# A change to a kernel

A Trainium2 kernel in raw Bass. Each change is traced through the code before it is run; then its result is given, and at the end why.

## The inputs

The reference program's inputs, by name, type and shape:

~~~text
L0_attn_x: float32 [2, 2048, 256]
L0_attn_W_attn: float32 [256, 768]
L0_attn_b_attn: float32 [768]
L0_attn_W_proj: float32 [256, 256]
L0_attn_b_proj: float32 [256]
L0_attn_omega: float32 [16, 128]
L0_ffn_Wg: float32 [4, 256]
L0_ffn_bg: float32 [4]
L0_ffn_Wi: float32 [1024, 256]
L0_ffn_Wo: float32 [256, 1024]
L0_ffn_A: float32 [4, 4, 256]
L0_ffn_B: float32 [4, 1024, 4]
L0_c: float32 [2, 256]
L0_wmod: float32 [256, 1536]
~~~

## The kernel

This version passes the check below. Parts that the changes do not touch are left out, as marked.

~~~python
from contextlib import ExitStack
import concourse.bass as bass
from concourse import mybir
P = 128
B, SEQ, C = 2, 2048, 256
H, DH, M = 16, 16, 128
F, E, R = 1024, 4, 4
T = 512
NT = T // P
KT = C // P
FT = F // P
NB = B * SEQ // T
BLOCKS_PER_ROW = SEQ // T
PAIRS = H // 2
GROUP = 4
GROUPS = H // GROUP
VA = P // GROUP
PAIR_ROWS = 2 * DH
XROWS = 3 * PAIR_ROWS + 4
LORA = E * R
LROWS = 96
LOGIT_ROW = 96
EPS_LN = 1e-5
EPS_DEN = 1e-6 * M
Q_SCALE = DH ** -0.5
TILES = 6
PAD = -3.0e38
AHEAD = {0: 1, 1: 1, 2: 2, 3: 1, 5: 1, 6: 1, 7: 1, 8: 1, 9: 2, 10: 1}
assert sum(AHEAD.values()) == 2 * TILES
QK_MOVES = (slice(0, 2), slice(2, 3), slice(3, 4))
ATTN_LOADS = 8
LATE_LOADS = 5 + E
ALU = mybir.AluOpType
ACT = mybir.ActivationFunctionType
AX = mybir.AxisListType
F32 = mybir.dt.float32
F32R = mybir.dt.float32r
CONSTS = {"ident": P, "causal": P, "headsum": VA, "prio": E}
class Signal:
    def __init__(self, sem, per):
        self.sem, self.per = sem, per
    def at(self, n, c):
        return n * self.per + c
def wait(eng, signal, n, c):
    eng.wait_ge(signal.sem, signal.at(n, c))
def build(nc, x, w_attn, b_attn, w_proj, b_proj, omega, wg, bg, wi, wo, lora_a, lora_b, cond, wmod,
          consts, norm_rows, out, parts_out, norms_out):
    ctx = ExitStack()
    with ctx:
        def sb(name, shape, dt=F32):
            return ctx.enter_context(nc.sbuf_tensor(name, shape, dt))
        def sig(name, per=0):
            return Signal(ctx.enter_context(nc.semaphore(name)), per)
        const = sb("const", [P, sum(CONSTS.values())])
        at, cols = 0, {}
# ... lines 56 to 64 left out
        lora_w = sb("lora_w", [LROWS, F], F32R)
        omega_x = sb("omega_x", [XROWS, 2 * M], F32R)
        om_r, om_l = sb("om_r", [DH, M], F32R), sb("om_l", [DH, M], F32R)
        nrow_r = sb("nrow_r", [4, 2 * M], F32R)
        qk_bias = sb("qk_bias", [P, 4])
        v_bias = sb("v_bias", [P, C])
# ... lines 71 to 78 left out
        cT, sT = sb("cT", [P, KT, B]), sb("sT", [P, KT, B])
        tok = sb("tok", [P, NT, C])
        xr = sb("xr", [P, NT, C])
        stats, mv = sb("stats", [P, NT, 6]), sb("mv", [P, NT, 2])
        var_eps, rstd = sb("var_eps", [P, NT]), sb("rstd", [P, NT])
        neg_mean, shift = sb("neg_mean", [P, NT]), sb("shift", [P, NT])
        h_r, h_l = sb("h_r", [P, KT, T], F32R), sb("h_l", [P, KT, T], F32R)
        qk_r, qk_l = sb("qk_r", [P, 4, T], F32R), sb("qk_l", [P, 4, T], F32R)
        norm_r, norm_l = sb("norm_r", [P, T], F32R), sb("norm_l", [P, T], F32R)
        xq = sb("xq", [XROWS, 2, PAIRS, T], F32R)
        v_ones = sb("v_ones", [P, NT, H, VA])
        phq = sb("phq", [P, 2, GROUP, T])
        phkT = sb("phkT", [P, 2, 2, T])
        am_phk = sb("am_phk", [P, 3, GROUP, T])
        am = am_phk[:, 0]
        prod_sb = sb("prod_sb", [P, NT, 2, P])
        s_sb = sb("s_sb", [P, NT, P])
        oT_sb = s_sb
        state = sb("state", [P, 2, GROUPS, P])
# ... lines 98 to 104 left out
        wsum, w1 = sb("wsum", [P, NT]), sb("w1", [P, NT])
        qk_sq = phq[:, 0]
        g, rho = phq[:, 1], am[:, 3]
        yT = phkT[:, 0]
        y = tg[:].rearrange("p b (t c) -> p (b t) c", t=2)
        g_r, g_l, low = qk_r[:, 0:3], qk_l[:, 0:3], qk_r[0:LROWS, 3]
        r2, lg = am[:, 0:2], am[:, 2]
        h_f = am_phk[:, 1, 0:2]
        flat = lambda ap: ap.rearrange("p a t -> p (a t)")
        wmod_raw = [[flat(phq[:, 0])[:, 2 * k * C:2 * (k + 1) * C] for k in range(KT)],
                    [flat(phq[:, 1])[:, 4 * k * C:4 * (k + 1) * C] for k in range(KT)]]
        wa_raw = [flat(phkT[:, k])[:, 0:3 * C] for k in range(KT)]
        wi_raw = [flat(am_phk[:, 2, 2 * k:2 * k + 2]) for k in range(2)]
        wo_raw = [flat(am[:, 2 * k:2 * k + 2]) for k in range(KT)]
# ... lines 119 to 126 left out
        def bank(name):
            return ctx.enter_context(nc.psum_tensor(name, [P, 512], F32))
        ring = [bank(f"ring{i}") for i in range(4)]
        pa = [bank("pa0"), bank("pa1")]
        prod = ctx.enter_context(nc.psum_tensor("prod", [P, NT, 2, P], F32))
# ... lines 132 to 134 left out
        score_bank = lambda q, a: (pa if q else pb)[a]
        proj_bank = lambda tile: pb[tile % 2] if tile < 2 * TILES else ring[tile % 4]
        ld_cond, ld_x, ld_const = sig("ld_cond"), sig("ld_x"), sig("ld_const")
        ld_mod = [sig("ld_mod0"), sig("ld_mod1")]
        ld_attn, ld_late, ld_low = sig("ld_attn"), sig("ld_late"), sig("ld_low")
        om_parts, om_moved = sig("om_parts"), sig("om_moved")
        set_const, set_silu, set_wa, set_mod = (sig("set_" + x) for x in ("const", "silu", "wa", "mod"))
        set_gate = [sig("set_ga"), sig("set_gb")]
        set_act, mods_ps, gates_ps, set_pool = sig("set_act"), sig("mods_ps"), sig("gates_ps"), sig("set_pool")
        wp_done = sig("wp_done")
        bias_gated = sig("bias_gated")
        late_pe, late_vec, late_act = sig("late_pe"), sig("late_vec"), sig("late_act")
        x_loaded, tok_free = sig("x_loaded", 16), sig("tok_free", 1)
        ln1_vec, ln1_pool, hn_ready = sig("ln1_vec", 10), sig("ln1_pool", 2), sig("hn_ready", 4)
        hT_ps, hT_r, hT_parts = sig("hT_ps", 2), sig("hT_r", 4), sig("hT_parts", 2)
        qk_ps, sq_ready = sig("qk_ps", 4), sig("sq_ready", 4)
        qk_split = sig("qk_split", 4)
        norm_mm, norm_full, norm_split = sig("norm_mm", 1), sig("norm_full", 1), sig("norm_split", 1)
        qk_out = [sig(name, 2 * 16) for name in ("q_out", "k0_out", "k1_out")]
        norm_out = sig("norm_out", 2 * 16)
        moved, moved_late = sig("moved", 10 * 16), sig("moved_late", 3 * 16)
        v_ps, v_done = sig("v_ps", 2), sig("v_done", 2)
        proj_ps, exp_done = sig("proj_ps", PAIRS * TILES), sig("exp_done", PAIRS * TILES)
        a_ps, am_done = sig("a_ps", H), sig("am_done", H)
        prod_ps, d_ps = sig("prod_ps", GROUPS), sig("d_ps", GROUPS)
        copied = [sig("copied0", GROUPS), sig("copied1", GROUPS)]
        s_step, read_ps = sig("s_step", (NT + 1) * GROUPS), sig("read_ps", GROUPS)
        oT_added, o_ps, y_step = sig("oT_added", GROUPS), sig("o_ps", GROUPS), sig("y_step", 3 * GROUPS)
        mod2_set, mod1_set, mod2c_set = sig("mod2_set", 1), sig("mod1_set", 1), sig("mod2c_set", 1)
        yT_ps, yT_done, prj_ps = sig("yT_ps", 2), sig("yT_done", 2), sig("prj_ps", 2)
# ... lines 165 to 179 left out
        out_rows = out.rearrange("b (n t p) c -> (b n) p t c", p=P, t=NT)
        def block_rows(rows, n):
            return rows[n] if isinstance(n, int) else rows[bass.ds(n, 1)].rearrange("o p t c -> p (o t) c")
        def over_tiles(row, k):
            return row.rearrange("p (o w) -> p o w", o=1).broadcast_to([P, k, row.shape[1]])
        def last_bc(ap, k):
            return ap.broadcast_to([ap.shape[0], ap.shape[1], k])
        block = ctx.enter_context(nc.Block())
        @block.sync
        def _(sp):
            def move(dst, src):
                return sp.dma_start(dst.bitcast(F32), src.bitcast(F32))
            def load(signal, *pairs):
                for dst, src in pairs:
                    sp.dma_start(dst, src, allow_slow_non_contiguous=True).then_inc(signal.sem, 16)
            row_bc = lambda ap, w: ap.rearrange("(o c) -> o c", o=1).broadcast_to([P, w])
            load(ld_cond, *((cT[:, k, :], cond[:, k * P:(k + 1) * P].rearrange("b p -> p b")) for k in range(KT)))
            load(ld_x, (tok[:], x_rows[0]))
            load(ld_const, (const[:], consts))
            for half, w in enumerate((slice(0, 2 * C), slice(2 * C, 6 * C))):
                load(ld_mod[half], *((wmod_raw[half][k], wmod[k * P:(k + 1) * P, w]) for k in range(KT)))
            load(ld_attn, (om_f, omega), (nrow_f, norm_rows),
# ... lines 202 to 210 left out
            assert len(late) == LATE_LOADS
            for dst, src in late:
                sp.dma_start(dst, src).then_inc(ld_late.sem, 16)
            sp.dma_start(xr[:], x_rows[0]).then_inc(xr_loaded.sem, 16)
            sp.wait_ge(set_pool.sem, 1)
            a_rows = lora_a.rearrange("e r d -> (e r) d")
            for q in range(3):
                sp.dma_start(low_raw[32 * q:32 * q + LORA, :], a_rows).then_inc(ld_low.sem, 16)
            sp.dma_start(low_raw[LOGIT_ROW:LOGIT_ROW + E, :], wg).then_inc(ld_low.sem, 16)
            sp.wait_ge(om_parts.sem, 4)
            for a in range(2):
                for k, part in enumerate((om_r, om_l, om_r)):
                    row = k * PAIR_ROWS + a * DH
                    move(omega_x[row:row + DH, a * M:(a + 1) * M], part[:]).then_inc(om_moved.sem, 16)
            move(omega_x[3 * PAIR_ROWS:XROWS, :], nrow_r[:]).then_inc(om_moved.sem, 16)
            sp.sem_inc(out_done.sem, out_done.per)
            sp.sem_inc(scaled.sem, scaled.per)
            def front_moves(n):
                def send(k):
                    tiles = QK_MOVES[k]
                    wait(sp, qk_split, n, tiles.stop)
                    for part, src in enumerate((qk_r, qk_l)):
                        sp.dma_start(parts_out[part, tiles].rearrange("j p t -> p j t"),
                                     src[:, tiles, :].bitcast(F32)).then_inc(qk_out[k].sem, 16)
                def fetch(k, signal):
                    wait(sp, qk_out[k], n, 32)
                    tiles = QK_MOVES[k]
                    kind, first = tiles.start // 2, tiles.start % 2 * (PAIRS // 2)
                    pairs = slice(first, first + (tiles.stop - tiles.start) * (PAIRS // 2))
                    for copy, part in enumerate((0, 0, 1)):
                        src = parts_out[part, tiles].rearrange("j (i r) t -> r (j i) t", r=PAIR_ROWS)
                        sp.dma_start(xq[copy * PAIR_ROWS:(copy + 1) * PAIR_ROWS, kind, pairs].bitcast(F32),
                                     src).then_inc(signal.sem, 16)
                send(0)
                send(1)
                fetch(0, moved)
                send(2)
                fetch(1, moved)
                wait(sp, norm_split, n, 1)
                for part, src in enumerate((norm_r, norm_l)):
                    sp.dma_start(norms_out[part], src[:].bitcast(F32)).then_inc(norm_out.sem, 16)
                wait(sp, norm_out, n, 32)
                for part in range(2):
                    row = 3 * PAIR_ROWS + 2 * part
                    for a in range(2):
                        src = norms_out[part].rearrange("(j r) t -> r j t", r=VA)[a * GROUP:(a + 1) * GROUP]
                        sp.dma_start(xq[row + a:row + a + 1].rearrange("o k (f i) t -> o (k f) i t", f=2).bitcast(F32),
                                     src.rearrange("i j t -> j i t").rearrange("(o j) i t -> o j i t", o=1))\
                            .then_inc(moved.sem, 16)
                fetch(2, moved_late)
            def ffn_stores(n):
                dst = block_rows(out_rows, n)
                for b in range(2):
                    wait(sp, fin, n, b + 1)
                    sp.dma_start(dst[:, 2 * b:2 * b + 2, :],
                                 tg[:, b, :].rearrange("p (t c) -> p t c", t=2)).then_inc(out_done.sem, 16)
            front_moves(0)
            with sp.Fori(0, NB - 1) as i:
                wait(sp, tok_free, i, 1)
                sp.dma_start(tok[:], block_rows(x_rows, i + 1)).then_inc(x_loaded.sem, 16)
                front_moves(i + 1)
                ffn_stores(i)
                sp.dma_start(xr[:], block_rows(x_rows, i + 1)).then_inc(xr_loaded.sem, 16)
            ffn_stores(NB - 1)
            wait(sp, out_done, NB, out_done.per)
        @block.tensor
        def _(pe):
            def split3(dst, w_r, w_l, v_r, v_l, first, last, shared=False):
                pe.matmul(dst, w_r, v_r, start=first, stop=False, skip_group_check=shared)
                pe.matmul(dst, w_l, v_r, start=False, stop=False, skip_group_check=shared)
                return pe.matmul(dst, w_r, v_l, start=False, stop=last, skip_group_check=shared)
# ... lines 282 to 294 left out
            def setup_gates():
                for which, dst in ((2, pb[0]), (5, pb[1])):
                    for b in range(B):
                        for k in range(KT):
                            mm = pe.matmul(dst[:, b * C:(b + 1) * C], s_rep[:, k, b, :],
                                           wmod_raw[1][k][:, (which - 2) * C:(which - 1) * C],
                                           start=k == 0, stop=k == KT - 1)
                    mm.then_inc(gates_ps.sem, 1)
            def transpose1(n):
                wait(pe, hn_ready, n, NT)
                for k in range(KT):
                    for t in range(NT):
                        mm = pe.transpose(ring[k][:, t * P:(t + 1) * P], tok[:, t, k * P:(k + 1) * P], ident)
                    mm.then_inc(hT_ps.sem, 1)
            def qk(n, j, ks=range(KT)):
                for k in ks:
                    if j == 0:
                        wait(pe, hT_parts, n, k + 1)
                    w = slice(j * P, (j + 1) * P)
                    mm = split3(qk_bank[j][:], wa_r[:, k, w], wa_l[:, k, w], h_r[:, k, :], h_l[:, k, :],
                                k == 0, k == KT - 1)
                if KT - 1 in ks:
                    mm.then_inc(qk_ps.sem, 1)
            def norms(n):
                wait(pe, sq_ready, n, 4)
                for j in range(4):
                    mm = pe.matmul(ring[0][j * VA:(j + 1) * VA, :], headsum, qk_sq[:, j, :], start=True, stop=True)
                mm.then_inc(norm_mm.sem, 1)
            def values(n):
                for t in range(NT):
                    dst = pb[t // 2][:, t % 2 * C:(t % 2 + 1) * C]
                    tt = slice(t * P, (t + 1) * P)
                    for k in range(KT):
                        mm = split3(dst, h_r[:, k, tt], h_l[:, k, tt],
                                    wa_r[:, k, 2 * C:3 * C], wa_l[:, k, 2 * C:3 * C], k == 0, k == KT - 1)
                    if t % 2:
                        mm.then_inc(v_ps.sem, 1)
            def setup_late():
                pe.wait_ge(ld_late.sem, 16 * LATE_LOADS)
                wait(pe, norm_split, 0, 1)
                for k in range(KT):
                    for half in range(2):
                        for t in range(4):
                            mm = pe.transpose(ring[2 * k + half][:, t * P:(t + 1) * P],
                                              wi_raw[half][:, t * C + k * P:t * C + (k + 1) * P], ident)
                        mm.then_inc(late_pe.sem, 1)
                pe.wait_ge(set_mod.sem, 4)
                for gate in set_gate:
                    pe.wait_ge(gate.sem, 3)
                for q in range(4):
                    for t in range(2):
                        for k in range(KT):
                            f = (2 * q + t) * P
                            mm = pe.transpose((*pa, *pb)[q][:, (t * KT + k) * P:(t * KT + k + 1) * P],
                                              wo_raw[k][:, f:f + P], ident)
                    mm.then_inc(late_pe.sem, 1)
                pe.wait_ge(ld_low.sem, 16 * 4)
                pe.wait_ge(late_vec.sem, 1)
                for k in range(KT):
                    mm = pe.transpose(ring[0][:, k * P:(k + 1) * P], low_raw[:, k * P:(k + 1) * P], ident)
                mm.then_inc(late_pe.sem, 1)
                pe.wait_ge(set_pool.sem, 9)
                pe.wait_ge(late_vec.sem, 3)
                for half, src in enumerate((mk1, mk2)):
                    for t in range(4):
                        mm = pe.transpose(ring[1 + half][0:LROWS, t * P:(t + 1) * P], src[:, t, :], ident)
                    mm.then_inc(late_pe.sem, 1)
                pe.wait_ge(late_act.sem, 8)
                pe.wait_ge(late_vec.sem, 8)
            def features(n, p, tiles=range(TILES)):
                for k in tiles:
                    tile = p * TILES + k
                    dst = proj_bank(tile)
                    if tile == 0:
                        wait(pe, moved, n, moved.per)
                    if tile == PAIRS // 2 * TILES:
                        wait(pe, moved_late, n, moved_late.per)
                    if 2 <= tile < 2 * TILES:
                        wait(pe, exp_done, n, tile - 1)
                    if tile >= 2 * TILES + 4:
                        wait(pe, exp_done, n, tile - 3)
                    if k < 4:
                        mm = pe.matmul(dst[:], omega_x[:, k // 2 * M:(k // 2 + 1) * M], xq[:, k % 2, p, :],
                                       start=True, stop=True)
                    else:
                        for c in range(2):
                            t = (2 * (k - 4) + c) * P
                            mm = pe.matmul(dst[:, c * 2 * M:(c + 1) * 2 * M], xq[:, 1, p, t:t + P], omega_x[:],
                                           start=True, stop=True)
                    mm.then_inc(proj_ps.sem, 1)
            def scores(n, q, a):
                if q:
                    wait(pe, exp_done, n, q * TILES + 2 * a + 2)
                if q == 0:
                    wait(pe, exp_done, n, 2 * TILES)
                if q == 1:
                    wait(pe, scaled, n, 2 * a + 2)
                if q > 1:
                    wait(pe, am_done, n, 2 * (q - 1) + a + 1)
                for c in range(NT):
                    tt = slice(c * P, (c + 1) * P)
                    mm = pe.matmul(score_bank(q, a)[:, tt], phkT[:, q % 2, a, tt],
                                   phq[:, q // 2 % 2, 2 * (q % 2) + a, tt], start=True, stop=True)
                mm.then_inc(a_ps.sem, 1)
            def products(n, gr):
# ... lines 400 to 403 left out
                wait(pe, am_done, n, GROUP * (gr + 1))
                wait(pe, exp_done, n, 2 * TILES * (gr + 1))
                for j in range(GROUP):
                    rows = slice(j * VA, (j + 1) * VA)
                    for c in range(NT):
                        both = am_phk[:, 0:2 + gr % 2:1 + gr % 2, j, c * P:(c + 1) * P]
                        mm = pe.matmul(prod[rows, c], v_ones[:, c, GROUP * gr + j, :], both, start=True, stop=True)
                mm.then_inc(prod_ps.sem, 1)
            def state_transpose(n, gr):
                for c in range(NT):
                    if c % 2 == 0:
                        wait(pe, copied[c // 2], n, gr + 1)
                    mm = pe.transpose(prod[:, c, 1, :], prod_sb[:, c, 1, :], ident)
                mm.then_inc(d_ps.sem, 1)
            def state_reads(n, gr):
                wait(pe, s_step, n, (NT + 1) * (gr + 1))
                for j in range(GROUP):
                    rows = slice(j * VA, (j + 1) * VA)
                    for c in range(NT):
                        mm = pe.matmul(prod[rows, c, 1, :], s_sb[:, c, rows], phq[:, gr % 2, j, c * P:(c + 1) * P],
                                       start=True, stop=True)
                mm.then_inc(read_ps.sem, 1)
            def out_transpose(n, gr):
                wait(pe, oT_added, n, gr + 1)
                for c in range(NT):
                    mm = pe.transpose(prod[:, c, 0, :], oT_sb[:, c, :], ident)
                mm.then_inc(o_ps.sem, 1)
            def attend(n, front_next):
                scores(n, 0, 0)
                scores(n, 0, 1)
                features(n, 2, range(4))
                scores(n, 1, 0)
                features(n, 2, range(4, TILES))
                scores(n, 1, 1)
                features(n, 3, range(4))
                for gr in range(GROUPS):
                    more = gr + 1 < GROUPS
                    q = 2 * gr + 2
                    products(n, gr)
                    if q + 1 < PAIRS:
                        features(n, q + 1, range(4, TILES))
                    if more:
                        scores(n, q, 0)
                    elif front_next:
                        qk(n + 1, 0, [0])
                        qk(n + 1, 1, [0])
                    state_transpose(n, gr)
                    if more:
                        scores(n, q, 1)
                        scores(n, q + 1, 0)
                    elif front_next:
                        qk(n + 1, 0, [1])
                        qk(n + 1, 1, [1])
                        qk(n + 1, 2, [0])
                    state_reads(n, gr)
                    if q + 2 < PAIRS:
                        features(n, q + 2, range(4))
                    elif more:
                        scores(n, q + 1, 1)
                    elif front_next:
                        qk(n + 1, 2, [1])
                    out_transpose(n, gr)
                    if q + 2 < PAIRS:
                        features(n, q + 2, range(4, TILES))
                        scores(n, q + 1, 1)
                        features(n, q + 3, range(4))
                    elif more and front_next:
                        wait(pe, exp_done, n, PAIRS * TILES)
                        transpose1(n + 1)
            def y_transpose(n):
                wait(pe, y_step, n, 3 * GROUPS)
                for k in range(KT):
                    for t in range(NT):
                        mm = pe.transpose(ring[k][:, t * P:(t + 1) * P], y[:, t, k * P:(k + 1) * P], ident)
                    mm.then_inc(yT_ps.sem, 1)
# ... lines 479 to 491 left out
            def base(n, f, ks=range(KT)):
                if f >= 4:
                    wait(pe, r2_done, n, f - 3)
                w = slice(f * P, (f + 1) * P)
                for k in ks:
                    if f == 0:
                        wait(pe, h2_parts, n, k + 1)
                    split3(z_bank[f % 4][:], wi_r[:, k, w], wi_l[:, k, w], h_r[:, k, :], h_l[:, k, :], k == 0, False)
# ... lines 500 to 525 left out
            def masks(n):
                for src, need, dst in ((mk1, 18, pa[1]), (mk2, 21, pa[0])):
                    wait(pe, rt, n, need)
                    for t in range(NT):
                        mm = pe.transpose(dst[0:LROWS, t * P:(t + 1) * P], src[:, t, :], ident)
                    mm.then_inc(mask_ps.sem, 1)
            def ratio(n):
                for t in range(NT):
                    mm = pe.transpose(pa[1][:, t * P:(t + 1) * P], r2[:, 0, t * P:(t + 1) * P], ident)
                mm.then_inc(rho_ps.sem, 1)
            def experts(n, front_next):
# ... lines 537 to 539 left out
                for f in range(FT + 3):
# ... lines 541 to 558 left out
                    if front_next:
                        for _ in range(AHEAD.get(f, 0)):
                            features(n + 1, tile // TILES, [tile % TILES])
                            tile += 1
                    if f >= 3:
# ... lines 564 to 567 left out
                        for t in range(NT):
                            tt = slice(t * P, (t + 1) * P)
                            mm = split3(pa[t // 2][:, t % 2 * C:(t % 2 + 1) * C], g_r[:, k % 3, tt], g_l[:, k % 3, tt],
                                        wo_r[:, k, :], wo_l[:, k, :], k == 0 and t % 2 == 0, k == FT - 1, True)
# ... lines 572 to 580 left out
            for j in range(2, 4):
                qk(0, j)
            norms(0)
            values(0)
            wait(pe, qk_split, 0, 4)
            setup_mods(1)
            wait(pe, v_done, 0, 2)
            setup_gates()
            setup_late()
            pe.wait_ge(om_moved.sem, 16 * 7)
            pe.nop().then_inc(tok_free.sem, 1)
            pe.wait_ge(bias_gated.sem, 1)
            features(0, 0)
            features(0, 1)
            pe.wait_ge(late_act.sem, 11)
            pe.wait_ge(late_vec.sem, 10)
            pe.wait_ge(wp_done.sem, B)
            def after_attend(n, front_next):
                if front_next:
# ... lines 600 to 616 left out
        def _(act):
            def setup():
                act.wait_ge(ld_cond.sem, 16 * KT)
                act.activation(sT[:], cT[:], ACT.Exp, scale=-1.0).then_inc(set_act.sem, 1)
                act.wait_ge(ld_attn.sem, 16 * ATTN_LOADS)
                act.activation(qk_bias[:], qk_bias[:], ACT.Copy, scale=Q_SCALE).then_inc(set_act.sem, 1)
            def front_hT(n):
                wait(act, mod1_set, n, 1)
                for k in range(KT):
                    wait(act, hT_ps, n, k + 1)
                    for dst in (h_f, h_r):
                        act.activation(dst[:, k, :], ring[k][:], ACT.Identity, bias=mod1_now[:, KT + k:KT + k + 1],
                                       scale=mod1_now[:, k:k + 1]).then_inc(hT_r.sem, 1)
            def front_qk(n, j):
                wait(act, qk_ps, n, j + 1)
                act.activation(qk_r[:, j, :], qk_bank[j][:], ACT.Identity,
                               bias=qk_bias[:, j:j + 1])
                act.activation(qk_sq[:, j, :], qk_bank[j][:], ACT.Square,
                               bias=qk_bias[:, j:j + 1]).then_inc(sq_ready.sem, 1)
            def front_norm(n):
                wait(act, norm_mm, n, 1)
                act.activation(norm_r[:], ring[0][:], ACT.Copy).then_inc(norm_full.sem, 1)
            def setup_late():
                for q in range(4):
                    act.wait_ge(late_pe.sem, q + 1)
                    w = slice(q % 2 * T, (q % 2 + 1) * T)
                    act.activation(wi_r[:, q // 2, w], ring[q][:], ACT.Copy).then_inc(late_act.sem, 1)
                for q in range(4):
                    act.wait_ge(late_pe.sem, 5 + q)
                    act.activation(wo_r[:, 2 * q:2 * q + 2, :].rearrange("p t c -> p (t c)"), (*pa, *pb)[q][:],
                                   ACT.Copy).then_inc(late_act.sem, 1)
                act.wait_ge(late_pe.sem, 9)
                act.activation(low_t[:].rearrange("p k m -> p (k m)"), ring[0][:, 0:KT * P],
                               ACT.Copy).then_inc(late_act.sem, 1)
                for half in range(2):
                    act.wait_ge(late_pe.sem, 10 + half)
                    act.activation(lora_w[:, half * T:(half + 1) * T], ring[1 + half][0:LROWS, :],
                                   ACT.Copy).then_inc(late_act.sem, 1)
            def features(n, q, tiles):
                for k in tiles:
                    tile = q * TILES + k
                    wait(act, proj_ps, n, tile + 1)
                    slot = q // 2 % 2
                    if k >= 4:
                        c = 2 * (k - 4) * P
                        dst = am_phk[:, 1 + slot, 2 * (q % 2):2 * (q % 2) + 2, c:c + 2 * P]\
                            .rearrange("p a (c m) -> p c a m", c=2)
                        src = proj_bank(tile)[:].rearrange("p (c a m) -> p c a m", c=2, a=2)
                    else:
                        dst = (phq[:, slot, 2 * (q % 2) + k // 2, :], phkT[:, q % 2, k // 2, :])[k % 2]
                        src = proj_bank(tile)[:]
                    act.activation(dst, src, ACT.Exp).then_inc(exp_done.sem, 1)
            def attend(n, front_next):
                features(n, 2, range(TILES))
                for gr in range(GROUPS):
                    ahead = 2 * gr + 3
                    if ahead < PAIRS:
                        features(n, ahead, range(4))
                    wait(act, prod_ps, n, gr + 1)
                    act.activation(prod_sb[:, 0:2].rearrange("p c k m -> p (c k m)"), pb[0],
                                   ACT.Copy).then_inc(copied[0].sem, 1)
                    if ahead < PAIRS:
                        features(n, ahead, range(4, TILES))
                    if ahead + 1 < PAIRS:
                        features(n, ahead + 1, range(TILES))
                    if front_next and gr == GROUPS - 2:
                        front_hT(n + 1)
            def y_copy(n):
                for k in range(KT):
                    wait(act, yT_ps, n, k + 1)
                    act.activation(yT[:, k, :], ring[k][:], ACT.Copy).then_inc(yT_done.sem, 1)
            def ffn(n, front_next):
# ... lines 689 to 701 left out
                if front_next:
                    for signal in qk_out:
                        wait(act, signal, n + 1, 32)
                act.activation(low, ring[2][0:LROWS, :], ACT.Copy).then_inc(low_high.sem, 1)
                wait(act, rt, n, 10)
# ... lines 707 to 751 left out
        def _(dve):
            def chain(signal):
                count = [0]
                def step(ins):
                    count[0] += 1
                    ins.then_inc(signal.sem, 1)
                    dve.wait_ge(signal.sem, count[0])
                return step
            def setup_constants():
                for tile, value in ((neg_half[:], -0.5), (state[:], 0.0),
                                    (v_ones[:, :, :, DH:VA], 1.0)):
                    dve.memset(tile, value).then_inc(set_const.sem, 1)
                dve.memset(omega_x[:].bitcast(F32), 0.0).then_inc(om_parts.sem, 1)
            def setup_silu():
                step = chain(set_silu)
                c_col, s_col = (ap[:].rearrange("p k b -> p (k b)") for ap in (cT, sT))
                dve.wait_ge(set_act.sem, 1)
                step(dve.tensor_scalar(ex[:, 0, 0:KT * B], s_col, 1.0, None, ALU.add))
                step(dve.reciprocal(exo[:, 0, 0:KT * B], ex[:, 0, 0:KT * B]))
                step(dve.tensor_tensor(s_col, c_col, exo[:, 0, 0:KT * B], ALU.mult))
                step(dve.tensor_copy(s_rep.rearrange("p k b m -> p (k b) m"),
                                     last_bc(sT[:].rearrange("p k (b o) -> p (k b) o", o=1), P)))
            mod_step = chain(set_mod)
            def setup_mods(step):
                dve.wait_ge(mods_ps.sem, step + 1)
                mods = pa[0][:, 0:8 * B].rearrange("p (m b) -> p b m", b=B)[:, :, 4 * step:4 * step + 4]
                dst = (mod1, mod2)[step][:, :, (0, 2 * C)[step]:]
                mod_step(dve.tensor_scalar(dst[:, :, 0:KT], mods[:, :, 0:KT], 1.0, None, ALU.add))
                mod_step(dve.tensor_copy(dst[:, :, KT:2 * KT], mods[:, :, KT:2 * KT]))
                if step == 0:
                    dve.tensor_copy(mod1_now[:], mod1[:, 0, :]).then_inc(mod1_set.sem, 1)
            def setup_attention():
                dve.wait_ge(ld_attn.sem, 16 * ATTN_LOADS)
                dve.tensor_copy(om_r[:], om_f).then_inc(om_parts.sem, 1)
                dve.tensor_copy(nrow_r[:], nrow_f).then_inc(om_parts.sem, 1)
                qk, v = slice(0, 2 * C), slice(2 * C, 3 * C)
                for k in range(KT):
# ... lines 789 to 799 left out
            def setup_gates():
                for q, dst in enumerate((ga_rows, mod2[:, :, 0:C])):
                    step = chain(set_gate[q])
                    raw = pb[q].rearrange("p (b c) -> p b c", b=B)
                    half_sign, twice_abs = gate_tmp
                    dve.wait_ge(gates_ps.sem, q + 1)
                    step(dve.tensor_scalar(half_sign, raw, 0.0, 0.5, ALU.is_ge, ALU.subtract))
                    step(dve.scalar_tensor_tensor(twice_abs, raw, 4.0, half_sign, ALU.mult, ALU.mult))
                    step(dve.scalar_tensor_tensor(dst, twice_abs, 0.5, half_sign, ALU.max, ALU.mult))
            def row_of(mod, n):
                row = n // BLOCKS_PER_ROW
                return mod[:, row, :] if isinstance(n, int) else \
                    mod[:, bass.ds(row, 1), :].rearrange("p o c -> p (o c)")
            def aggregate(n, vec):
                for t in range(NT):
                    dve.bn_aggr(mv[:, t, :], stats[:, t, :]).then_inc(vec.sem, 1)
                wait(dve, vec, n, 2 * NT)
                dve.tensor_scalar(var_eps[:], mv[:, :, 1], EPS_LN, None, ALU.add).then_inc(vec.sem, 1)
                dve.tensor_scalar(neg_mean[:], mv[:, :, 0], -1.0, None, ALU.mult).then_inc(vec.sem, 1)
            def normalize_apply(n, src, pool, ready):
                wait(dve, pool, n, 1)
                for t in range(NT if src is tok else 2):
                    dve.tensor_scalar(tok[:, t, :], src[:, t, :], mv[:, t, 0:1], rstd[:, t:t + 1],
                                      ALU.subtract, ALU.mult).then_inc(ready.sem, 1)
# ... lines 824 to 834 left out
            def h2_copy(n):
                wait(dve, h2_ps, n, 2)
                dve.tensor_scalar(h_f[:, 1, :], ring[1][:], mod2_cols[:, 1:2], mod2_cols[:, KT + 1:KT + 2],
                                  ALU.mult, ALU.add).then_inc(h2_full[1].sem, 1)
            def split_h(n, rounded, per, parts, ks=range(KT)):
                for k in ks:
                    wait(dve, rounded, n, per * (k + 1))
                    dve.tensor_tensor(h_l[:, k, :], h_f[:, k, :], h_r[:, k, :].bitcast(F32),
                                      ALU.subtract).then_inc(parts.sem, 1)
            def split_qk(n, j):
                wait(dve, sq_ready, n, j + 1)
                dve.scalar_tensor_tensor(qk_l[:, j, :], qk_bank[j][:], qk_bias[:, j:j + 1],
                                         qk_r[:, j, :].bitcast(F32), ALU.add, ALU.subtract).then_inc(qk_split.sem, 1)
            def split_norm(n):
                wait(dve, norm_full, n, 1)
                dve.tensor_tensor(norm_l[:], ring[0][:], norm_r[:].bitcast(F32),
                                  ALU.subtract).then_inc(norm_split.sem, 1)
            def values(n, halves=range(2)):
                for b in halves:
                    wait(dve, v_ps, n, b + 1)
                    dve.tensor_tensor(v_ones[:, 2 * b:2 * b + 2, :, 0:DH],
                                      pb[b].rearrange("p (t h d) -> p t h d", t=2, d=DH),
                                      over_tiles(v_bias[:], 2).rearrange("p t (h d) -> p t h d", d=DH),
                                      ALU.add).then_inc(v_done.sem, 1)
            def setup_late():
                for q in range(4):
                    dve.wait_ge(late_act.sem, q + 1)
                    w = slice(q % 2 * T, (q % 2 + 1) * T)
                    dve.tensor_tensor(wi_l[:, q // 2, w], ring[q][:], wi_r[:, q // 2, w].bitcast(F32),
                                      ALU.subtract).then_inc(late_vec.sem, 1)
                for q in range(4):
                    dve.wait_ge(late_act.sem, 5 + q)
                    two = slice(2 * q, 2 * q + 2)
                    dve.tensor_tensor(wo_l[:, two, :].rearrange("p t c -> p (t c)"), (*pa, *pb)[q][:],
                                      wo_r[:, two, :].rearrange("p t c -> p (t c)").bitcast(F32),
                                      ALU.subtract).then_inc(late_vec.sem, 1)
                for half in range(2):
                    dve.wait_ge(late_act.sem, 10 + half)
                    w = slice(half * T, (half + 1) * T)
                    dve.tensor_tensor(lora_w[32:64, w], ring[1 + half][32:64, :], lora_w[32:64, w].bitcast(F32),
                                      ALU.subtract).then_inc(late_vec.sem, 1)
            def gate_projection():
                dve.wait_ge(ld_late.sem, 16 * LATE_LOADS)
                for row in range(B):
                    dve.tensor_tensor(wp_ga[:, row], wp, over_tiles(ga_rows[:, row], KT),
                                      ALU.mult).then_inc(wp_done.sem, 1)
            def causal_scores(n, q, a):
                wait(dve, a_ps, n, 2 * q + a + 1)
                dve.tensor_tensor(am[:, 2 * (q % 2) + a, :].rearrange("p (c t) -> p c t", c=NT),
                                  score_bank(q, a)[:].rearrange("p (c t) -> p c t", c=NT),
                                  over_tiles(causal, NT), ALU.min).then_inc(am_done.sem, 1)
# ... lines 886 to 896 left out
            def add_reads(n, gr):
                wait(dve, read_ps, n, gr + 1)
                dve.tensor_tensor(oT_sb[:], prod_sb[:, :, 0, :], prod[:, :, 1, :], ALU.add).then_inc(oT_added.sem, 1)
            def divide(n, gr):
# ... lines 901 to 903 left out
                o = prod[:, :, 0, :].rearrange("p c (j d) -> p c j d", j=GROUP)
                dve.tensor_scalar(den[:], o[:, :, :, DH], EPS_DEN, None, ALU.add).then_inc(y_step.sem, 1)
                wait(dve, y_step, n, 3 * gr + 1)
                dve.reciprocal(rden[:], den[:]).then_inc(y_step.sem, 1)
# ... lines 908 to 912 left out
            def attend(n, front_next):
                for q in range(2):
                    for a in range(2):
                        causal_scores(n, q, a)
                for gr in range(GROUPS):
                    more = gr + 1 < GROUPS
                    q = 2 * gr + 2
                    wait(dve, prod_ps, n, gr + 1)
                    dve.tensor_copy(prod_sb[:, 2:4].rearrange("p c k m -> p (c k m)"), pb[1])\
                        .then_inc(copied[1].sem, 1)
                    if front_next and gr == GROUPS - 1:
                        split_h(n + 1, hT_r, 2, hT_parts, [1])
                    if more:
                        causal_scores(n, q, 0)
                    advance_state(n, gr)
                    if more:
                        causal_scores(n, q, 1)
                        causal_scores(n, q + 1, 0)
                    elif front_next:
                        split_qk(n + 1, 0)
                    add_reads(n, gr)
                    if gr == GROUPS - 2:
                        causal_scores(n, q + 1, 1)
                    divide(n, gr)
                    if gr < GROUPS - 2:
                        causal_scores(n, q + 1, 1)
                    if front_next and gr == 0:
                        ln1_stats(n + 1, False)
                    if front_next and gr == 1:
                        normalize_apply(n + 1, tok, ln1_pool, hn_ready)
                    if front_next and gr == 2:
                        split_h(n + 1, hT_r, 2, hT_parts, [0])
# ... lines 945 to 958 left out
                def link(ins):
                    count[0] += 1
                    ins.then_inc(rt.sem, 1)
                def after(c=None):
                    wait(dve, rt, n, c or count[0])
# ... lines 964 to 970 left out
                def first_of_largest(values, largest, one):
                    link(dve.tensor_tensor(eq, values, col(largest), ALU.is_equal))
                    after()
                    link(dve.tensor_tensor(pr, eq, over_tiles(prio, NT), ALU.mult))
                    after()
                    link(dve.tensor_reduce(pm, pr, AX.X, ALU.max))
                    after()
                    link(dve.tensor_tensor(one, pr, col(pm), ALU.is_equal))
                    after()
# ... lines 980 to 1002 left out
            def mask_low(n, front_next):
                if front_next:
                    wait(dve, norm_out, n + 1, 32)
                wait(dve, low_split, n, 1)
                for q, (dst, src) in enumerate(((low1, pa[1][:]), (low2, pa[0][:]))):
                    wait(dve, mask_ps, n, q + 1)
                    dve.tensor_tensor(dst, low.bitcast(F32), src[0:LROWS],
                                      ALU.mult).then_inc(low_masked.sem, 1)
# ... lines 1011 to 1081 left out
                after_attend(i, True)
            attend(NB - 1, False)
            after_attend(NB - 1, False)
        @block.gpsimd
        def _(pool):
            def setup():
                pool.memset(low_raw, 0.0).then_inc(set_pool.sem, 1)
                pool.memset(mk1[:], 0.0).then_inc(set_pool.sem, 1)
                pool.memset(mk2[:], 0.0).then_inc(set_pool.sem, 1)
                pool.wait_ge(ld_late.sem, 16 * LATE_LOADS)
                pool.wait_ge(set_pool.sem, 3)
                for half, mk in enumerate((mk1, mk2)):
                    for q in range(3):
                        pool.tensor_copy(mk[:, :, 32 * q:32 * q + LORA],
                                         lora_raw[:, 4 * half:4 * half + 4].rearrange("p t e r -> p t (e r)"))\
                            .then_inc(set_pool.sem, 1)
            def gate_bias():
                pool.wait_ge(set_gate[0].sem, 3)
                pool.tensor_tensor(mod2[:, :, C:2 * C], ga_rows, over_tiles(bp_row, B), ALU.mult)\
                    .then_inc(bias_gated.sem, 1)
                pool.wait_ge(bias_gated.sem, 1)
                pool.wait_ge(set_gate[1].sem, 3)
                pool.wait_ge(set_mod.sem, 4)
            def rstd_of(n, vec, sem):
                wait(pool, vec, n, 2 * NT + 1)
                pool.tensor_tensor(rstd[:], var_eps[:], neg_half[:], ALU.pow).then_inc(sem.sem, 1)
                wait(pool, vec, n, 2 * NT + 2)
                wait(pool, sem, n, 1)
                pool.tensor_tensor(shift[:], neg_mean[:], rstd[:], ALU.mult).then_inc(sem.sem, 1)
            def attend(n, front_next):
                row = n // BLOCKS_PER_ROW
                src = mod2[:, row, 0:2 * C] if isinstance(n, int) else \
                    mod2[:, bass.ds(row, 1), 0:2 * C].rearrange("p o c -> p (o c)")
                pool.tensor_copy(mod2_now[:], src).then_inc(mod2_set.sem, 1)
                if front_next:
                    rstd_of(n + 1, ln1_vec, ln1_pool)
            def residual(n):
                wait(pool, xr_loaded, n, 16)
                wait(pool, mod2_set, n, 1)
                two = xr[:]
                pool.tensor_tensor(two, two, over_tiles(bpg_now, NT), ALU.add).then_inc(xr_biased.sem, 1)
            pool.wait_ge(set_const.sem, 1)
            rstd_of(0, ln1_vec, ln1_pool)
            setup()
            gate_bias()
            with pool.Fori(0, NB - 1) as i:
                attend(i, True)
                residual(i)
                rstd_of(i, ln2_vec, ln2_pool)
                wait(pool, scaled, i + 1, NT)
            attend(NB - 1, False)
            residual(NB - 1)
            rstd_of(NB - 1, ln2_vec, ln2_pool)
def constants():
# ... lines 1136 to 1139 left out
    headsum = np.zeros((P, VA), np.float32)
    for p in range(P):
        h = p // DH
        headsum[p, h % 2 * GROUP + h // 2] = 1
    prio = np.broadcast_to(np.arange(E, 0, -1, dtype=np.float32), (P, E))
    consts = np.concatenate([ident, causal, headsum, prio], 1)
    rows = np.zeros((4, 2 * M), np.float32)
    for part in range(2):
        for a in range(2):
            rows[2 * part + a, a * M:(a + 1) * M] = -0.5
    return {"consts": np.ascontiguousarray(consts), "norm_rows": rows}
_INS = ['L0_attn_x', 'L0_attn_W_attn', 'L0_attn_b_attn', 'L0_attn_W_proj', 'L0_attn_b_proj', 'L0_attn_omega',
        'L0_ffn_Wg', 'L0_ffn_bg', 'L0_ffn_Wi', 'L0_ffn_Wo', 'L0_ffn_A', 'L0_ffn_B', 'L0_c', 'L0_wmod',
        'consts', 'norm_rows']
def kernel(**inputs):
    import numpy as np
    import concourse.bacc as bacc
    from concourse.bass_utils import run_bass_kernel_spmd
    nc = bacc.Bacc("TRN2", target_bir_lowering=False, num_devices=1)
    inputs = {**inputs, **constants()}
    arrays, args = {}, []
    for name in _INS:
        a = np.ascontiguousarray(inputs[name])
        arrays[f"in_{name}"] = a
        args.append(nc.dram_tensor(f"in_{name}", a.shape, mybir.dt.from_np(a.dtype), kind="ExternalInput").ap())
    out = nc.dram_tensor("out_x", (B, SEQ, C), F32, kind="ExternalOutput").ap()
    parts_out = nc.dram_tensor("qk_parts", (2, 4, P, T), F32, kind="Internal").ap()
    norms_out = nc.dram_tensor("norm_parts", (2, P, T), F32, kind="Internal").ap()
    build(nc, *args, out, parts_out, norms_out)
    r = run_bass_kernel_spmd(nc, [arrays], core_ids=[0])
    return r.results[0]["out_x"]
~~~

## The check

Each version is built for the chip and then run in the instruction-level simulator with its race detector on. The run must end, and the outputs must be finite and agree with the reference within bounds. A version can fail by a data race, a semaphore race, a deadlock, NaN or inf, wrong values, a read of memory that it has not written, or a refusal by the build. The simulator fills memory that was never written with NaN and refuses most reads of bytes that still belong to an earlier tile.

## Change 1, to the kernel above

~~~diff
--- before.py
+++ after.py
@@ -16,7 +16,10 @@
 GROUPS = H // GROUP
 VA = P // GROUP
 PAIR_ROWS = 2 * DH
-XROWS = 3 * PAIR_ROWS + 4
+HEAD_ROWS = 64
+NORM_ROW = 3 * DH
+KROWS = NORM_ROW + 2
+XROWS = HEAD_ROWS + KROWS
 LORA = E * R
 LROWS = 96
 LOGIT_ROW = 96
@@ -25,7 +28,7 @@
 Q_SCALE = DH ** -0.5
 TILES = 6
 PAD = -3.0e38
-AHEAD = {0: 1, 1: 1, 2: 2, 3: 1, 5: 1, 6: 1, 7: 1, 8: 1, 9: 2, 10: 1}
+AHEAD = {0: 2, 2: 2, 3: 1, 4: 1, 6: 2, 8: 2, 9: 1, 10: 1}
 assert sum(AHEAD.values()) == 2 * TILES
 QK_MOVES = (slice(0, 2), slice(2, 3), slice(3, 4))
 ATTN_LOADS = 8
@@ -85,7 +88,7 @@
         h_r, h_l = sb("h_r", [P, KT, T], F32R), sb("h_l", [P, KT, T], F32R)
         qk_r, qk_l = sb("qk_r", [P, 4, T], F32R), sb("qk_l", [P, 4, T], F32R)
         norm_r, norm_l = sb("norm_r", [P, T], F32R), sb("norm_l", [P, T], F32R)
-        xq = sb("xq", [XROWS, 2, PAIRS, T], F32R)
+        xq = sb("xq", [2 * HEAD_ROWS, 2, PAIRS, T], F32R)
         v_ones = sb("v_ones", [P, NT, H, VA])
         phq = sb("phq", [P, 2, GROUP, T])
         phkT = sb("phkT", [P, 2, 2, T])
@@ -152,7 +155,7 @@
         norm_mm, norm_full, norm_split = sig("norm_mm", 1), sig("norm_full", 1), sig("norm_split", 1)
         qk_out = [sig(name, 2 * 16) for name in ("q_out", "k0_out", "k1_out")]
         norm_out = sig("norm_out", 2 * 16)
-        moved, moved_late = sig("moved", 10 * 16), sig("moved_late", 3 * 16)
+        moved, moved_late = sig("moved", 16 * 16), sig("moved_late", 6 * 16)
         v_ps, v_done = sig("v_ps", 2), sig("v_done", 2)
         proj_ps, exp_done = sig("proj_ps", PAIRS * TILES), sig("exp_done", PAIRS * TILES)
         a_ps, am_done = sig("a_ps", H), sig("am_done", H)
@@ -220,9 +223,10 @@
             sp.wait_ge(om_parts.sem, 4)
             for a in range(2):
                 for k, part in enumerate((om_r, om_l, om_r)):
-                    row = k * PAIR_ROWS + a * DH
+                    row = a * HEAD_ROWS + k * DH
                     move(omega_x[row:row + DH, a * M:(a + 1) * M], part[:]).then_inc(om_moved.sem, 16)
-            move(omega_x[3 * PAIR_ROWS:XROWS, :], nrow_r[:]).then_inc(om_moved.sem, 16)
+                row = a * HEAD_ROWS + NORM_ROW
+                move(omega_x[row:row + 2, :], nrow_r[2 * a:2 * a + 2, :]).then_inc(om_moved.sem, 16)
             sp.sem_inc(out_done.sem, out_done.per)
             sp.sem_inc(scaled.sem, scaled.per)
             def front_moves(n):
@@ -238,9 +242,10 @@
                     kind, first = tiles.start // 2, tiles.start % 2 * (PAIRS // 2)
                     pairs = slice(first, first + (tiles.stop - tiles.start) * (PAIRS // 2))
                     for copy, part in enumerate((0, 0, 1)):
-                        src = parts_out[part, tiles].rearrange("j (i r) t -> r (j i) t", r=PAIR_ROWS)
-                        sp.dma_start(xq[copy * PAIR_ROWS:(copy + 1) * PAIR_ROWS, kind, pairs].bitcast(F32),
-                                     src).then_inc(signal.sem, 16)
+                        for a in range(2):
+                            src = parts_out[part, tiles].rearrange("j (i a r) t -> a r (j i) t", a=2, r=DH)[a]
+                            row = a * HEAD_ROWS + copy * DH
+                            sp.dma_start(xq[row:row + DH, kind, pairs].bitcast(F32), src).then_inc(signal.sem, 16)
                 send(0)
                 send(1)
                 fetch(0, moved)
@@ -251,10 +256,10 @@
                     sp.dma_start(norms_out[part], src[:].bitcast(F32)).then_inc(norm_out.sem, 16)
                 wait(sp, norm_out, n, 32)
                 for part in range(2):
-                    row = 3 * PAIR_ROWS + 2 * part
                     for a in range(2):
+                        row = a * HEAD_ROWS + NORM_ROW + part
                         src = norms_out[part].rearrange("(j r) t -> r j t", r=VA)[a * GROUP:(a + 1) * GROUP]
-                        sp.dma_start(xq[row + a:row + a + 1].rearrange("o k (f i) t -> o (k f) i t", f=2).bitcast(F32),
+                        sp.dma_start(xq[row:row + 1].rearrange("o k (f i) t -> o (k f) i t", f=2).bitcast(F32),
                                      src.rearrange("i j t -> j i t").rearrange("(o j) i t -> o j i t", o=1))\
                             .then_inc(moved.sem, 16)
                 fetch(2, moved_late)
@@ -264,6 +269,7 @@
                     wait(sp, fin, n, b + 1)
                     sp.dma_start(dst[:, 2 * b:2 * b + 2, :],
                                  tg[:, b, :].rearrange("p (t c) -> p t c", t=2)).then_inc(out_done.sem, 16)
+            sp.wait_ge(set_pool.sem, 4)
             front_moves(0)
             with sp.Fori(0, NB - 1) as i:
                 wait(sp, tok_free, i, 1)
@@ -353,7 +359,7 @@
                 for k in range(KT):
                     mm = pe.transpose(ring[0][:, k * P:(k + 1) * P], low_raw[:, k * P:(k + 1) * P], ident)
                 mm.then_inc(late_pe.sem, 1)
-                pe.wait_ge(set_pool.sem, 9)
+                pe.wait_ge(set_pool.sem, 10)
                 pe.wait_ge(late_vec.sem, 3)
                 for half, src in enumerate((mk1, mk2)):
                     for t in range(4):
@@ -374,17 +380,18 @@
                     if tile >= 2 * TILES + 4:
                         wait(pe, exp_done, n, tile - 3)
                     if k < 4:
-                        mm = pe.matmul(dst[:], omega_x[:, k // 2 * M:(k // 2 + 1) * M], xq[:, k % 2, p, :],
+                        rows = slice(k % 2 * HEAD_ROWS, k % 2 * HEAD_ROWS + KROWS)
+                        mm = pe.matmul(dst[:], omega_x[rows, k % 2 * M:(k % 2 + 1) * M], xq[rows, k // 2, p, :],
                                        start=True, stop=True)
                     else:
                         for c in range(2):
                             t = (2 * (k - 4) + c) * P
-                            mm = pe.matmul(dst[:, c * 2 * M:(c + 1) * 2 * M], xq[:, 1, p, t:t + P], omega_x[:],
+                            mm = pe.matmul(dst[:, c * 2 * M:(c + 1) * 2 * M], xq[0:XROWS, 1, p, t:t + P], omega_x[:],
                                            start=True, stop=True)
                     mm.then_inc(proj_ps.sem, 1)
             def scores(n, q, a):
                 if q:
-                    wait(pe, exp_done, n, q * TILES + 2 * a + 2)
+                    wait(pe, exp_done, n, q * TILES + a + 3)
                 if q == 0:
                     wait(pe, exp_done, n, 2 * TILES)
                 if q == 1:
@@ -587,7 +594,7 @@
             wait(pe, v_done, 0, 2)
             setup_gates()
             setup_late()
-            pe.wait_ge(om_moved.sem, 16 * 7)
+            pe.wait_ge(om_moved.sem, 16 * 8)
             pe.nop().then_inc(tok_free.sem, 1)
             pe.wait_ge(bias_gated.sem, 1)
             features(0, 0)
@@ -663,7 +670,7 @@
                             .rearrange("p a (c m) -> p c a m", c=2)
                         src = proj_bank(tile)[:].rearrange("p (c a m) -> p c a m", c=2, a=2)
                     else:
-                        dst = (phq[:, slot, 2 * (q % 2) + k // 2, :], phkT[:, q % 2, k // 2, :])[k % 2]
+                        dst = (phq[:, slot, 2 * (q % 2) + k % 2, :], phkT[:, q % 2, k % 2, :])[k // 2]
                         src = proj_bank(tile)[:]
                     act.activation(dst, src, ACT.Exp).then_inc(exp_done.sem, 1)
             def attend(n, front_next):
@@ -1088,8 +1095,10 @@
                 pool.memset(low_raw, 0.0).then_inc(set_pool.sem, 1)
                 pool.memset(mk1[:], 0.0).then_inc(set_pool.sem, 1)
                 pool.memset(mk2[:], 0.0).then_inc(set_pool.sem, 1)
+                pool.wait_ge(set_pool.sem, 3)
+                pool.memset(xq[32:HEAD_ROWS].bitcast(F32), 0.0).then_inc(set_pool.sem, 1)
                 pool.wait_ge(ld_late.sem, 16 * LATE_LOADS)
-                pool.wait_ge(set_pool.sem, 3)
+                pool.wait_ge(set_pool.sem, 4)
                 for half, mk in enumerate((mk1, mk2)):
                     for q in range(3):
                         pool.tensor_copy(mk[:, :, 32 * q:32 * q + LORA],
@@ -1146,7 +1155,7 @@
     rows = np.zeros((4, 2 * M), np.float32)
     for part in range(2):
         for a in range(2):
-            rows[2 * part + a, a * M:(a + 1) * M] = -0.5
+            rows[2 * a + part, a * M:(a + 1) * M] = -0.5
     return {"consts": np.ascontiguousarray(consts), "norm_rows": rows}
 _INS = ['L0_attn_x', 'L0_attn_W_attn', 'L0_attn_b_attn', 'L0_attn_W_proj', 'L0_attn_b_proj', 'L0_attn_omega',
         'L0_ffn_Wg', 'L0_ffn_bg', 'L0_ffn_Wi', 'L0_ffn_Wo', 'L0_ffn_A', 'L0_ffn_B', 'L0_c', 'L0_wmod',
~~~

### Trace

**Step 1. The hunks in order.**
- Constants: `HEAD_ROWS = 64`, `NORM_ROW = 48`, `KROWS = 50`, `XROWS = 114`. `omega_x` becomes [114, 256].
- `AHEAD`: new spread of the early feature tiles over expert steps.
- `xq`: 128 partitions instead of 100.
- `moved` per block 16*16, `moved_late` 6*16.
- `omega_x` assembly: head a at rows 64a, norm rows at 64a+48; eight `om_moved` DMAs.
- `fetch`: split by a, 16 rows per DMA. Norm rows go to 64a+48+part.
- SP: `sp.wait_ge(set_pool.sem, 4)` before `front_moves(0)`.
- PE: `set_pool` wait 9→10; features use row slices and a new k order; `scores` waits for `q*TILES + a + 3`; `om_moved` 16*8.
- ACT: destination of tile k reordered.
- Pool: one more wait, one memset of `xq[32:64]`, later wait 3→4.
- Host: `norm_rows` row order 2a+part.

**Step 2. Space.** A tile's bytes are reserved on all 128 partitions whatever its row count. `xq` stays 2*8*512*4 = 32 KiB per partition, and `omega_x` stays 1 KiB. There is no growth.

**Step 3. Content of `omega_x`.** `dve.memset(omega_x...)` zeroes all 114 rows. For a=0 the moves fill rows 0-15 (om_r), 16-31 (om_l), 32-47 (om_r), columns 0-127, then rows 48-49 from `nrow_r[0:2]`. For a=1 they fill rows 64-111, columns 128-255, and rows 112-113 from `nrow_r[2:4]`. On the host, rows 0 and 1 hold -0.5 in columns 0-127, and rows 2 and 3 in columns 128-255. That is consistent with `rows[2 * a + part, ...]`. Rows 50-63 stay zero. The DMA count is 6+2 = 8, which matches `16 * 8`. The moves still follow `om_parts` >= 4.

**Step 4. Content of `xq`.** `"j (i a r) t -> a r (j i) t"` with a=2, r=16 gives i = 128/32 = 4. The strides of j (128 rows) and i (32 rows) merge, since 4*32 = 128. Row p of a tile is i*32 + a*16 + r, so it is head 2i+a, the same pair order as before. Copies (0, 0, 1) give x_r, x_r, x_l against om_r, om_l, om_r: the three split products agree. Destination shape is [16, pairs, 512], source [16, pairs, 512], with pairs 8 for k=0 and 4 for k=1, 2. Norms of part 0 and 1 go to rows 48, 49 and 112, 113; `headsum` still puts head 2j'+a at a*4 + j', matching `[a * GROUP:(a + 1) * GROUP]`.

**Step 5. DMA counts.** `moved`: fetch(0) 6, fetch(1) 6, norms 4 = 16. `moved_late`: fetch(2) 6. Only full totals are waited for, at tile 0 and tile 24, so an intermediate count from the shared semaphore releases nothing. The Trainium skill's DMA page warns of in-flight DMAs filling each other's count; a wait for the whole sum of a block cannot be met early, because the next block's sends need `qk_split` of n+1. The last trip reaches 8*256 = 2048.

**Step 6. Are rows 50-63 of `xq` ever read unwritten?** Tiles k=4, 5 read `xq[0:XROWS, 1, p, t:t + P]`, rows 0-113, so the gap is read; NaN times zero would give NaN. `pool.memset(xq[32:HEAD_ROWS].bitcast(F32), 0.0)` covers rows 32-63, both kinds and all pairs. No DMA writes rows 50-63 afterwards. Rows 0-49 and 64-113 come from `moved` or `moved_late`. Rows 114-127 are never read.

**Step 7. Does the memset race with the DMAs into rows 32-49?** Pool increments `set_pool` 1, 2, 3, waits for 3, then the memset makes it 4. SP waits for 4 before `front_moves(0)`, so every fetch follows it, and PE inherits it through `moved`. Copies only start after `set_pool.sem, 4`, so no other increment can supply the fourth. The total is 4+6 = 10, as PE awaits.

**Step 8. Could that SP wait deadlock?** Pool first needs `set_const`, then `rstd_of(0, ...)`, fed by tok's load, which SP issued early. None of the four memsets needs SP work after the new wait. The late and low loads precede it on SP. Closed. The alias definitions in left-out lines 119-126 are not guessed at.

**Step 9. Feature operands.** k=0: rows 0-49, columns 0-127, `xq[.., 0, p]`; k=1: rows 64-113, columns 128-255, kind 0; k=2, 3: kind 1. ACT writes `(phq[..k % 2..], phkT[..k % 2..])[k // 2]`, so q goes to phq and k to phkT, with a = k % 2. Both operands start at the same partition, 0 or 64, permitted by the TensorE page of the Trainium skill (0/32/64/96), and 50 rows fit in a 64-row strip. The memset begins at partition 32 with 32 partitions.

**Step 10. Do different row tiles meet in one bank?** Tiles k=0 and 1 may overlap in the array. Tile 0 goes to pb[0], tile 1 to pb[1]; 12 to ring[0], 13 to ring[1]. A bank is reused only after `exp_done` of its previous tile: tile 2 waits for 1, tile 16 for 13. The two writes of k=4 share one row range. No collision.

**Step 11. `scores` wait.** It reads phq a (tile a) and phkT a (tile 2+a); exp of tile 2+a gives q*6 + a + 3. Exact for a=0 (3) and a=1 (4). For q=5, a=0 the value is 33; `features(n, 5, range(4))` was issued at the end of gr=0, so tile 32 is on its way. For q=3 tile 20 precedes the loop. No cycle.

**Step 12. Overwrites under the new order.** Tiles of pair q+2 write phkT[q % 2]; PE issues `features(n, q + 2, range(4))` after both `scores(n, q, .)`, and matmuls complete in order. The phq slot gr % 2 is rewritten by pair 2gr+4 after `state_reads(n, gr)`. The order of k inside a pair does not matter.

**Step 13. `AHEAD`.** Sum: 2+2+1+1+2+2+1+1 = 12. Steps: t0, t1 at f0; t2, t3 at f2; t4 f3; t5 f4; t6, t7 f6; t8, t9 f8; t10 f9; t11 f10. Tile t awaits exp of t-2: t3@f2 needs t1@f0, t4@f3 needs t2@f2, t10@f9 needs t8@f8, each in an earlier step, the same minimum distance of one as before. Early tiles write phq slot 0, phkT and am_phk[:, 1], whereas `g` is phq[:, 1] and `r2`, `lg`, `rho` lie in am_phk[:, 0]. t1 moves to f0 and uses pb[1]; ACT's matching interleave and lines 537-558 are left out, so nothing is concluded from them.

**Step 14. Weighing.** No printed line yields a fault. The riskiest new access is the 114-row read over gap rows 50-63; `sp.wait_ge(set_pool.sem, 4)` with the memset closes it. Residual doubt lies in the unseen expert interleave around the moved tiles. The forecast is a pass.

Verdict before the run: it passes the check (chance of passing: 86 in 100).

### Result

The version passed the check. It also gave the right result on a Trainium2 chip.

## Why change 1 passed

A near version failed with a data race:

~~~text
RaceCondition: Serialization hazard (Pool instruction with Q7 core 2 writing SBUF partitions 32-47 then Pool instruction with Q7 core 0 writing SBUF partitions 32-47): the earlier instruction is Pool instruction #10 and engine Pool is only synchronized with Pool instructions through #6 when the current instruction issues; two Q7 cores both reading, or both writing, the same 16 SBUF partitions at the same time can corrupt data and hang the Pool engine (seen on trn2 hardware). Make the Pool engine wait for the earlier instruction's completion before it issues the current one.
Earlier instruction:
[cut]
~~~

From that version to this one:

~~~diff
--- before.py
+++ after.py
@@ -1096,4 +1096,5 @@
                 pool.memset(mk1[:], 0.0).then_inc(set_pool.sem, 1)
                 pool.memset(mk2[:], 0.0).then_inc(set_pool.sem, 1)
+                pool.wait_ge(set_pool.sem, 3)
                 pool.memset(xq[32:HEAD_ROWS].bitcast(F32), 0.0).then_inc(set_pool.sem, 1)
                 pool.wait_ge(ld_late.sem, 16 * LATE_LOADS)
~~~

The version passed in the simulator and on the chip. The sharpest risk lies on the Pool queue. `pool.memset(xq[32:HEAD_ROWS].bitcast(F32), 0.0)` starts at partition 32. Q7 cores are counted from an operand's start partition, so core 0 writes partitions 32-47 there. In a memset that starts at partition 0, such as `pool.memset(mk2[:], 0.0)`, core 2 writes them.

The Trainium skill's GPSIMD page says consecutive Pool instructions are no barrier between cores. The message carries the deciding rule: two Q7 cores both writing the same 16 partitions at once can corrupt data and hang the engine, even though the tiles differ.

The added `pool.wait_ge(set_pool.sem, 3)` makes all three earlier memsets complete first. Without that one line the near version stopped: core 2, then core 0, on partitions 32-47, with Pool synchronized only through #6, short of the earlier instruction #10, when the later one issued. The printed message does not name the pair; #10 is likely one of those memsets and the later one the `xq` memset.

In the other direction, `pool.wait_ge(set_pool.sem, 4)` holds the `tensor_copy` loop behind the `xq` memset. The kernel before the change lacked the memset that starts at partition 32. The gap rows 50-63, read by the 114-row matmuls, are zeroed by that memset before SP starts `front_moves(0)`.

The trace in hindsight. Steps 6 and 7 carried the forecast: the memset fills the gap rows, and SP waits for it. The recounts hold: 16 and 6 DMAs, `set_pool` 4+6 = 10, 8*256 = 2048.

The central risk was missed. Step 7 quotes "waits for 3" but tests only the DMAs, and step 9 notes that the memset "begins at partition 32" without drawing the Q7 consequence; step 14 names the gap rows instead. Steps 8 and 13 left unseen aliases and the expert interleave open; the pass shows no fault there in the run. Step 13's list of early-tile targets omits that `h_f` also lies in `am_phk[:, 1, 0:2]`.

To carry over. When a Pool instruction is added whose operand starts at another partition than its Pool neighbours, count the Q7 cores from each operand's start and check that a wait on completion separates instructions that put different cores on the same 16 partitions, even for different tiles.
